# A change to a kernel

A Trainium2 kernel in raw Bass. Each change is traced through the code before it is run; then its result is given, and at the end why.

## The inputs

From the reference program:

~~~python
kernel_name = 'mk_cond_resid_d4_seqx_r4_5d671f'
~~~

The reference program's inputs, by name, type and shape:

~~~text
x: float32 [128, 64, 1024]
cond_128: float32 [128, 128]
fside_S_0: float32 [64]
L0_cond_weight: float32 [64, 16, 9]
L0_cond_c_weight: float32 [64, 128]
L1_cond_W0: float32 [128, 128]
L1_cond_b0: float32 [128]
L1_cond_W1: float32 [128, 128]
L1_cond_b1: float32 [128]
L1_cond_W2: float32 [128, 8]
L1_cond_b2: float32 [8]
L1_cond_weight: float32 [8, 64, 64, 1]
L1_cond_bias_k: float32 [8, 64]
L2_cond_W0: float32 [128, 128]
L2_cond_b0: float32 [128]
L2_cond_W1: float32 [128, 128]
L2_cond_b1: float32 [128]
L2_cond_W2: float32 [128, 8]
L2_cond_b2: float32 [8]
L2_cond_weight: float32 [8, 64, 64, 1]
L2_cond_bias_k: float32 [8, 64]
L3_cond_W0: float32 [128, 128]
L3_cond_b0: float32 [128]
L3_cond_W1: float32 [128, 128]
L3_cond_b1: float32 [128]
L3_cond_W2: float32 [128, 8]
L3_cond_b2: float32 [8]
L3_cond_weight: float32 [8, 64, 64, 1]
L3_cond_bias_k: float32 [8, 64]
~~~

## The kernel

This version passes the check below. Lines that stand in the diff are not repeated here, as marked.

~~~python
from contextlib import ExitStack
import numpy as np
import concourse.bass as bass
from concourse import mybir
F32 = mybir.dt.float32
F32R = mybir.dt.float32r
ALU = mybir.AluOpType
ACT = mybir.ActivationFunctionType
AX_X = mybir.AxisListType.X
B, C, L = 128, 64, 1024
G, CG = 4, 16
TAPS, PAD = 9, 4
# ... lines 13 to 18 stand in the diff
D = 128
K = 8
KR = K + 1
PARTS = 4
NL = 3
N = S * J
NH = C // 2
# ... lines 26 to 45 stand in the diff
        def sem(name):
            return ctx.enter_context(nc.semaphore(name))
# ... lines 48 to 70 stand in the diff
        recip = sb("recip", [B, NL])
        att = sb("att", [B, NL, K])
        att_pad = sb("att_pad", [B, NL, 128], F32R)
        att_parts = att_pad[:, :, 0:PARTS * KR].rearrange("b n (t k) -> b n t k", t=PARTS)
        att_t = sb("att_t", [128, NL, B], F32R)
        vrow = sb("vrow", [B, C])
# ... lines 77 to 89 stand in the diff
        a21_dup = sb("a21_dup", [128, 2, PR, G, 2, CG])
# ... lines 91 to 98 stand in the diff
        x_in = [sem("x_in0"), sem("x_in1")]
        stored = [sem("stored0"), sem("stored1")]
        ones_set, toep_set, zeros_set = sem("ones_set"), sem("toep_set"), sem("zeros_set")
        hid1_ps, hid1_set, hid2_ps, hid2_set = sem("hid1_ps"), sem("hid1_set"), sem("hid2_ps"), sem("hid2_set")
        c0_ps, c0_set = sem("c0_ps"), sem("c0_set")
        logit_ps, centred, exp_set, att_set = sem("logit_ps"), sem("centred"), sem("exp_set"), sem("att_set")
        softmax_chain, bias_chain = sem("softmax_chain"), sem("bias_chain")
# ... lines 106 to 126 stand in the diff
        block = ctx.enter_context(nc.Block())
        @block.sync
        def _(sp):
            def load(q, par):
                sp.dma_start(x_sb[:, par].rearrange("p g s j -> p (g s j)"),
                             x_h[bass.ds(q * 128, 128), :]).then_inc(x_in[par], 16)
            def store(q, par):
                sp.wait_ge(out_act, 2 * q + 2)
# ... lines 135 to 167 stand in the diff
            pool.wait_ge(parts_zero, 1)
            nc.gpsimd.memset(att_parts[:, :, 0::2, K:KR].bitcast(F32), 1.0).then_inc(parts_zero, 1)
# ... lines 170 to 219 stand in the diff
                              start=True, stop=True)
# ... lines 221 to 226 stand in the diff
                              a21_dup[:, par, pr].rearrange("p g r i -> p (g r i)"), a3_diag[:, par, pr, :],
                              start=True, stop=True)
# ... lines 229 to 236 stand in the diff
                v_hi, v_lo = y_hi[:, par, :, s, :], y_lo[:, par, :, s, :]
                o = mix_ps[s % 2][:, :].rearrange("p (h j) -> p h j", h=QP)
                mm(o, m_hi, v_hi, start=True, stop=False)
                mm(o, m_lo, v_hi, start=False, stop=False)
                mm(o, m_hi, v_lo, start=False, stop=True).then_inc(mix_done, 1)
            pe.wait_ge(net_in, 32)
            pe.wait_ge(ones_set, 2)
            for n in range(NL):
                last = mm(bank[4][:, B * n:B * n + B], w0[:, n, :], cond, start=True, stop=True)
            last.then_inc(hid1_ps, 1)
# ... lines 247 to 266 stand in the diff
                    pe.wait_ge(c0_set, 2)
                else:
                    pe.wait_ge(vcol_set, n)
                mm(bank[5][:, :], vcol[:], mixrow[:, n, :], start=True, stop=True).then_inc(prod_ps, 1)
            def bias_turn(n):
                pe.wait_ge(vrow_set, n + 1)
# ... lines 273 to 282 stand in the diff
            for t in range(NTAB):
                n, c = divmod(t, TG)
                if t >= len(t_bank):
                    pe.wait_ge(tab_act, t - len(t_bank) + 1)
                    pe.wait_ge(tab_dve, dve_banks(t - len(t_bank) + 1))
                for i in range(NG):
# ... lines 289 to 298 stand in the diff
                    bias_products(1)
                if t == BIAS_TURNS[1]:
                    bias_turn(1)
                if t == BIAS_PRODUCTS[1]:
                    bias_products(2)
# ... lines 304 to 309 stand in the diff
            mix(0, 0, 0)
            pe.wait_ge(vcol_set, NL)
            mix(0, 0, 1)
# ... lines 313 to 337 stand in the diff
                for pr in range(PR):
                    src = pair_ps[:, C * pr:C * pr + C].rearrange("p (g o i) -> p g o i", g=G, o=1)
                    nc.scalar.activation(a21_dup[:, par, pr], src.to_broadcast([128, G, 2, CG]),
                                         ACT.Copy).then_inc(a21_set, 1)
            def mix_high(q, par):
                act.wait_ge(mixf_set, 2 * q + 2)
                nc.scalar.activation(mix_hi[:, par].rearrange("p s n -> p (s n)"),
                                     mix_f[:].rearrange("p a r o -> p (a r o)"), ACT.Copy).then_inc(mixhi_set, 1)
            def finish(q, it, par, s):
                act.wait_ge(mix_done, 4 * q + s + 1)
                if s == 0:
                    wait(act, stored[par], 16 * it)
                nc.scalar.activation(out_sb[:, par, s, :], mix_ps[s % 2][:, :], ACT.Identity,
                                     bias=beta[:, bass.ds(S * q + s, 1)]).then_inc(out_act, 1)
            act.wait_ge(hid1_ps, 1)
# ... lines 353 to 373 stand in the diff
                for half in range(1 if shared(t) else 2):
                    src = t_bank[t % 3][C * half:C * half + C, :].rearrange("m (i p h) -> m p i h", i=NG, h=2)
                    at = NH * half + NG * c
                    for h in range(2):
                        last = nc.scalar.activation(table[n][C * h:C * h + C, :, at:at + NG],
                                                    src[:, :, :, h], ACT.Copy)
                last.then_inc(tab_act, 1)
# ... lines 381 to 426 stand in the diff
                for r in range(2):
                    nc.vector.tensor_scalar(mix_f[:, :, r, :], src, parity[:, r:r + 1], None,
                                            ALU.mult).then_inc(mixf_set, 1)
            def mix_low(q, par):
                dve.wait_ge(mixhi_set, q + 1)
                nc.vector.tensor_tensor(mix_lo[:, par].rearrange("p s n -> p (s n)"),
                                        mix_f[:].rearrange("p a r o -> p (a r o)"),
                                        mix_hi[:, par].rearrange("p s n -> p (s n)").bitcast(F32),
                                        ALU.subtract).then_inc(mixlo_set, 1)
            def finish(q, it, par, s):
                dve.wait_ge(mix_done, 4 * q + s + 1)
                if s == 1:
                    wait(dve, stored[par], 16 * it)
                nc.vector.tensor_scalar(out_sb[:, par, s, :], mix_ps[s % 2][:, :],
                                        beta[:, bass.ds(S * q + s, 1)], None, ALU.add).then_inc(out_dve, 1)
            def bias_sum(n):
                dve.wait_ge(prod_ps, n + 1)
                if n == 0:
                    dve.wait_ge(att_set, 1)
                for k in range(K):
                    if n + k:
                        dve.wait_ge(bias_chain, n * K + k)
                    ins = nc.vector.scalar_tensor_tensor(
                        out=vrow[:], in0=bank[5][:, C * k:C * k + C], scalar=att[:, n, k:k + 1], in1=vrow[:],
                        op0=ALU.mult, op1=ALU.add).then_inc(bias_chain, 1)
                dve.wait_ge(bias_chain, n * K + K)
                if n < NL - 1:
                    nc.vector.tensor_copy(top[:, 0:1], vrow[:, 0:1]).then_inc(vrow_set, 1)
# ... lines 455 to 474 stand in the diff
            dve.wait_ge(softmax_chain, 1)
            nc.vector.tensor_tensor(expo[:], logits, top[:].unsqueeze(2).to_broadcast([B, NL, K]),
                                    ALU.subtract).then_inc(centred, 1)
            dve.wait_ge(exp_set, 1)
            nc.vector.tensor_reduce(total[:], expo[:], AX_X, ALU.add).then_inc(softmax_chain, 1)
            dve.wait_ge(softmax_chain, 2)
            nc.vector.reciprocal(recip[:], total[:]).then_inc(softmax_chain, 1)
            dve.wait_ge(softmax_chain, 3)
            nc.vector.tensor_tensor(att[:], expo[:], recip[:].unsqueeze(2).to_broadcast([B, NL, K]),
                                    ALU.mult).then_inc(att_set, 1)
            dve.wait_ge(parts_zero, 2)
            dve.wait_ge(att_set, 1)
            twice = att[:].unsqueeze(2).to_broadcast([B, NL, 2, K])
            high = att_parts[:, :, 0::2, 0:K]
            nc.vector.tensor_copy(high, twice).then_inc(parts_set, 1)
# ... lines 490 to 499 stand in the diff
                src = t_bank[t % 3][C:2 * C, :].rearrange("m (i p h) -> m p i h", i=NG, h=2)
                at = NH + NG * c
                for h in range(2):
                    last = nc.vector.tensor_copy(table[n][C * h:C * h + C, :, at:at + NG], src[:, :, :, h])
                last.then_inc(tab_dve, 1)
            t_bank = [bank[4], bank[6], bank[7]]
# ... lines 506 to 561 stand in the diff
    eye = np.eye(C, dtype=f)
    def table_rows(w, m_is_out):
        w = np.concatenate([w, eye[None]])
        w = w if m_is_out else w.transpose(0, 2, 1)
        return w.reshape(KR, C, 2, NH).transpose(0, 3, 2, 1)
    def pack(parts, widths):
        parts = [np.asarray(parts[n]).reshape(-1, w) for n, w in widths.items()]
        rows = max(len(p) for p in parts)
        return np.concatenate([np.pad(p, ((0, rows - len(p)), (0, 0))) for p in parts], 1)
    ws = [a[p + "weight"].reshape(K, C, C) for p in mixes]
    net = {
        "cond": a["cond_128"].T,
        "w0": np.stack([a[p + "W0"] for p in mixes], 1),
        "w1": np.stack([a[p + "W1"] for p in mixes], 1),
        "w2": np.stack([a[p + "W2"] for p in mixes], 1),
# ... lines 577 to 589 stand in the diff
                                  biask[None]]),
        "mats": np.stack([table_rows(w, n == 0) for n, w in enumerate(ws)], 1).reshape(KR * CH, CW),
    }
    nc = bacc.Bacc("TRN2", target_bir_lowering=False, num_devices=1)
    sent, args = {}, []
    for name, v in arrays.items():
        v = np.ascontiguousarray(v)
        sent[f"in_{name}"] = v
        args.append(nc.dram_tensor(f"in_{name}", v.shape, mybir.dt.from_np(v.dtype), kind="ExternalInput").ap())
    args.append(nc.dram_tensor("out", (NQ * 128, S * QP * J), F32, kind="ExternalOutput").ap())
    cond_resid_kernel(nc, *args)
    got = run_bass_kernel_spmd(nc, [sent], core_ids=[0]).results[0]["out"]
    return got.reshape(NQ, G, 2, CG, S, QP, J).transpose(0, 4, 1, 3, 6, 5, 2).reshape(B, C, L)
~~~

## The check

Each version is built for the chip and then run in the instruction-level simulator with its race detector on. The run must end, and the outputs must be finite and agree with the reference within bounds. A version can fail by a data race, a semaphore race, a deadlock, NaN or inf, wrong values, a read of memory that it has not written, or a refusal by the build. The simulator fills memory that was never written with NaN and refuses most reads of bytes that still belong to an earlier tile.

## Change 1, to the kernel above

~~~diff
--- before.py
+++ after.py
@@ -13,6 +13,7 @@
 PH = 8
 J = L // PH
 QP = PH // 2
+JX = J + 1
 S = 4
 NQ = B // S
 PR = S // 2
@@ -26,20 +27,22 @@
 NG = 4
 TG = NH // NG
 NTAB = NL * TG
-BIAS_TURNS = (6, 14)
-BIAS_PRODUCTS = (8, 16)
+BIAS_TURNS = (5, 13)
+BIAS_PRODUCTS = (7, 15)
+CONV_AFTER = {3: (1, 0), 6: (1, 1), 9: (1, 2), 12: (1, 3), 16: (2, 0), 20: (2, 1)}
 CH = 12
 CW = NL * NH * 2 * C // CH
-NET = dict(cond=B, w0=NL * D, b01=2 * NL, cw=C, fcol=1, w1=NL * D, w2=NL * K, ident=128, parity=2)
+NET = dict(cond=B, w0=NL * D, b01=2 * NL, cw=C, fcol=1, w1=NL * D, w2=NL * K)
+KEPT = dict(ident=128, parity=2)
 ROW = dict(frow=C, b2=NL * K)
-TOEP = dict(toep=2 * G * QP * 32, eye_tap=QP * 32)
+TOEP = dict(toep=2 * G * 128, eye_tap=2 * 128)
 def columns(tile, widths):
     out, at = {}, 0
     for name, n in widths.items():
         out[name] = tile[:, at:at + n]
         at += n
     return out
-def cond_resid_kernel(nc, x_h, net_h, row_h, toep_h, mixrow_h, mats_h, out_h):
+def cond_resid_kernel(nc, x_h, net_h, kept_h, row_h, toep_h, mixrow_h, mats_h, out_h):
     with ExitStack() as ctx:
         def sb(name, shape, dt=F32):
             return ctx.enter_context(nc.sbuf_tensor(name, shape, dt))
@@ -48,23 +51,23 @@
         bank = [ctx.enter_context(nc.psum_tensor(f"bank{i}", [128, 512], F32)) for i in range(8)]
         conv_ps, mix_ps = bank[0:4], bank[4:6]
         pair_ps, comp_ps = bank[6], bank[7]
-        net = sb("net", [128, sum(NET.values())])
+        table = [sb(f"table{n}", [128, B // 2, C]) for n in range(NL)]
+        early = columns(table[2][:].rearrange("p b c -> p (b c)"), dict(net=sum(NET.values()), mixrow=NL * K * C))
+        net = early["net"]
+        mixrow = early["mixrow"][0:C + 1].rearrange("p (n m) -> p n m", n=NL)
+        kept = sb("kept", [128, sum(KEPT.values())])
         row = sb("row", [1, sum(ROW.values())])
-        toep_all = sb("toep_all", [128, sum(TOEP.values())])
         part = columns(net, NET)
-        cond, cw, ident, parity = part["cond"], part["cw"], part["ident"], part["parity"]
+        cond, cw = part["cond"], part["cw"]
+        ident, parity = columns(kept, KEPT).values()
         w0, w1, w2 = (part[n].rearrange("p (n m) -> p n m", n=NL) for n in ("w0", "w1", "w2"))
         b01 = part["b01"].rearrange("p (t n) -> p t n", t=2)
         fcol = part["fcol"][0:C, :]
         frow, b2 = columns(row, ROW).values()
-        toep, eye_tap = columns(toep_all, TOEP).values()
-        toep = toep.rearrange("p (d g h m) -> p d g h m", d=2, g=G, h=QP)
-        mixrow = sb("mixrow", [C + 1, NL, K * C])
-        mats_hi = sb("mats_hi", [KR * CH, CW], F32R)
+        toep_hi = sb("toep_hi", [128, 2, G, 128], F32R)
+        toep_lo = sb("toep_lo", [128, 2, G, 128], F32R)
         mixtab = sb("mixtab", [128, NL, NH, 2 * C], F32R)
         ones = sb("ones", [1, B])
-        hid1 = sb("hid1", [D, NL, B])
-        hid2 = sb("hid2", [D, NL, B])
         top = sb("top", [B, NL])
         expo = sb("expo", [B, NL, K])
         total = sb("total", [B, NL])
@@ -77,13 +80,20 @@
         vcol = sb("vcol", [C + 1, B])
         vdup = sb("vdup", [B, G, 2, CG])
         beta = sb("beta", [128, B])
-        table = [sb(f"table{n}", [128, B // 2, C]) for n in range(NL)]
-        x_sb = sb("x_sb", [128, 2, G, S, J])
+        x_sb = sb("x_sb", [128, 2, G, S, JX])
+        x_hi = sb("x_hi", [128, 2, G, S, JX], F32R)
+        x_lo = sb("x_lo", [128, 2, G, S, JX], F32R)
+        conv_sb = sb("conv_sb", [128, 2, G, N])
+        out_sb = sb("out_sb", [128, 2, S, QP * J])
+        y_sb, y_hi, y_lo = (mixtab[:, n].rearrange("p (r h s) j -> p r h s j", r=2, h=QP) for n in range(NL))
+        y_sb = y_sb.bitcast(F32)
         mats = x_sb[:, 1].rearrange("p g s j -> p (g s j)")[0:KR * CH, 0:CW]
-        y_hi = sb("y_hi", [128, 2, QP, S, J], F32R)
-        y_lo = sb("y_lo", [128, 2, QP, S, J], F32R)
-        out_sb = sb("out_sb", [128, 2, S, QP * J])
+        mats_hi = conv_sb[:, 1].rearrange("p g n -> p (g n)")[0:KR * CH, 0:CW].bitcast(F32R)
         mats_lo = out_sb[:, 0].rearrange("p s n -> p (s n)")[0:KR * CH, 0:CW].bitcast(F32R)
+        second = columns(out_sb[:, 1].rearrange("p s n -> p (s n)"), dict(TOEP, hid1=NL * B, hid2=NL * B))
+        toep, eye_tap = second["toep"], second["eye_tap"]
+        toep_all = out_sb[:, 1].rearrange("p s n -> p (s n)")[:, 0:sum(TOEP.values())]
+        hid1, hid2 = (second[n].rearrange("p (n b) -> p n b", n=NL) for n in ("hid1", "hid2"))
         a1_pair = sb("a1_pair", [128, 2, PR, C])
         a2_diag = sb("a2_diag", [128, 2, PR, 2 * C])
         a3_diag = sb("a3_diag", [128, 2, PR, 2 * C])
@@ -91,8 +101,8 @@
         mix_f = sb("mix_f", [128, S * G, 2, CG])
         mix_hi = sb("mix_hi", [128, 2, S, 128], F32R)
         mix_lo = sb("mix_lo", [128, 2, S, 128], F32R)
-        net_in, toep_in, mats_in, mixrow_in, tab_in = (
-            sem(n) for n in ("net_in", "toep_in", "mats_in", "mixrow_in", "tab_in"))
+        net_in, kept_in, toep_in, mats_in, mixrow_in, tab_in = (
+            sem(n) for n in ("net_in", "kept_in", "toep_in", "mats_in", "mixrow_in", "tab_in"))
         mats_hi_set, mats_lo_set, parts_zero, parts_set = (
             sem(n) for n in ("mats_hi_set", "mats_lo_set", "parts_zero", "parts_set"))
         mixtab_zero = sem("mixtab_zero")
@@ -106,21 +116,18 @@
         att_t_ps, att_t_set = sem("att_t_ps"), sem("att_t_set")
         prod_ps, vrow_set, vcol_ps, vcol_set = sem("prod_ps"), sem("vrow_set"), sem("vcol_ps"), sem("vcol_set")
         tab_ps, tab_act, tab_dve = sem("tab_ps"), sem("tab_act"), sem("tab_dve")
-        conv_done, hi_done, lo_done = sem("conv_done"), sem("hi_done"), sem("lo_done")
+        toep_hi_set, toep_lo_set = sem("toep_hi_set"), sem("toep_lo_set")
+        xhi_set, xlo_set, conv_done, conv_out = (sem(n) for n in ("xhi_set", "xlo_set", "conv_done", "conv_out"))
+        moved = [sem("moved0"), sem("moved1")]
+        yhi_set, ylo_set, a3_in = sem("yhi_set"), sem("ylo_set"), sem("a3_in")
         pair_in, a21_ps, a21_set, comp_done = sem("pair_in"), sem("a21_ps"), sem("a21_set"), sem("comp_done")
         mixf_set, mixhi_set, mixlo_set = sem("mixf_set"), sem("mixhi_set"), sem("mixlo_set")
         mix_done, out_act, out_dve = sem("mix_done"), sem("out_act"), sem("out_dve")
         def shared(t):
-            return t % 3 != 2
+            return t % 4 != 3
         def dve_banks(t):
             return sum(shared(u) for u in range(t))
         PEEL = 4
-        def steps(eng, step, first=0, last=NQ):
-            for q in range(first, PEEL):
-                step(q, q // 2, q % 2)
-            with eng.Fori(PEEL // 2, last // 2) as it:
-                for par in range(2):
-                    step(2 * it + par, it, par)
         def wait(eng, s, value):
             if not isinstance(value, int) or value > 0:
                 eng.wait_ge(s, value)
@@ -135,33 +142,57 @@
                 sp.wait_ge(out_dve, 2 * q + 2)
                 sp.dma_start(out_h[bass.ds(q * 128, 128), :],
                              out_sb[:, par].rearrange("p s n -> p (s n)")).then_inc(stored[par], 16)
-            sp.dma_start(net[:], net_h).then_inc(net_in, 16)
+            def move(q, par, g):
+                sp.wait_ge(conv_out, 4 * q + g + 1)
+                if g == 0:
+                    wait(sp, ylo_set, q - 1)
+                sp.dma_start(y_sb[32 * g:32 * g + 32, par].rearrange("p h s j -> p h (s j)"),
+                             conv_sb[:, par, g, :]).then_inc(moved[par], 16)
+            sp.dma_start(net, net_h).then_inc(net_in, 16)
+            sp.dma_start(kept[:], kept_h).then_inc(kept_in, 16)
             sp.dma_start(row[:], row_h).then_inc(net_in, 16)
-            sp.dma_start(toep_all[:], toep_h).then_inc(toep_in, 16)
+            sp.dma_start(toep_all, toep_h).then_inc(toep_in, 16)
+            sp.dma_start(mats, mats_h).then_inc(mats_in, 16)
             load(0, 0)
-            sp.dma_start(mats, mats_h).then_inc(mats_in, 16)
-            sp.dma_start(mixrow[:], mixrow_h).then_inc(mixrow_in, 16)
+            sp.dma_start(mixrow, mixrow_h).then_inc(mixrow_in, 16)
             sp.wait_ge(mixtab_zero, 2)
-            sp.wait_ge(zeros_set, 4)
-            for i, (src, ready) in enumerate(((mats_hi[:], mats_hi_set), (mats_lo, mats_lo_set))):
+            for i, (src, ready) in enumerate(((mats_hi, mats_hi_set), (mats_lo, mats_lo_set))):
                 sp.wait_ge(ready, 1)
                 for j in range(2):
                     rows = slice(KR * (2 * i + j), KR * (2 * i + j + 1))
                     dst = mixtab[rows].rearrange("k n c m -> k (n c m)").rearrange("k (c n) -> k c n", c=CH)
                     sp.dma_start(dst.bitcast(F32), src.bitcast(F32)).then_inc(tab_in, 16)
             load(1, 1)
-            def step(q, it, par):
-                sp.wait_ge(conv_done, 4 * q + 4)
-                load(q + 2, par)
-                if not isinstance(q, int) or q > 0:
-                    store(q - 1, 1 - par)
-            steps(sp, step, 0, NQ - 2)
+            sp.wait_ge(xhi_set, 1)
+            sp.wait_ge(xlo_set, 1)
+            load(2, 0)
+            sp.wait_ge(tab_ps, TG)
+            for g in range(G):
+                move(0, 0, g)
+            def step(q, par):
+                if not isinstance(q, int) or q + 2 < NQ:
+                    sp.wait_ge(xhi_set, q + 1)
+                    sp.wait_ge(xlo_set, q + 1)
+                    load(q + 2, par)
+                move(q, par, 0)
+                if not isinstance(q, int) or q >= 3:
+                    store(q - 3, 1 - par)
+                for g in range(1, G):
+                    move(q, par, g)
+            for q in range(1, PEEL):
+                step(q, q % 2)
+            with sp.Fori(PEEL // 2, NQ // 2 - 1) as it:
+                step(2 * it, 0)
+                step(2 * it + 1, 1)
+            step(NQ - 2, 0)
+            step(NQ - 1, 1)
             for q in range(NQ - 3, NQ):
                 store(q, q % 2)
             for par in range(2):
                 sp.wait_ge(stored[par], 16 * (NQ // 2))
         @block.gpsimd
         def _(pool):
+            nc.gpsimd.memset(mixtab[:, 1:].bitcast(F32), 0.0).then_inc(mixtab_zero, 1)
             nc.gpsimd.memset(ones[:], 1.0).then_inc(ones_set, 1)
             nc.gpsimd.memset(vcol[:], 1.0).then_inc(ones_set, 1)
             nc.gpsimd.memset(att_pad[:].bitcast(F32), 0.0).then_inc(parts_zero, 1)
@@ -170,50 +201,59 @@
             nc.gpsimd.memset(a2_diag[:], 0.0).then_inc(zeros_set, 1)
             nc.gpsimd.memset(a3_diag[:], 0.0).then_inc(zeros_set, 1)
             pool.wait_ge(zeros_set, 2)
-            nc.gpsimd.memset(mixtab[C // 2:C, 1:].bitcast(F32), 0.0).then_inc(zeros_set, 1)
-            pool.wait_ge(zeros_set, 3)
-            nc.gpsimd.memset(mixtab[C:, 1:].bitcast(F32), 0.0).then_inc(zeros_set, 1)
-            pool.wait_ge(zeros_set, 4)
-            pool.wait_ge(tab_act, NTAB)
-            pool.wait_ge(tab_dve, dve_banks(NTAB))
-            def step(q, it, par):
+            def lower_mats(q, par):
                 wait(pool, a21_ps, q - 1)
+                wait(pool, a3_in, 2 * q if not isinstance(q, int) or q > 1 else 0)
+                here = bass.ds(PR * q, PR)
+                wait(pool, pair_in, 3 * q)
+                nc.gpsimd.tensor_copy(a1_pair[:, par], table[0][:, here, :]).then_inc(pair_in, 1)
+                for h in range(2):
+                    rows = slice(C * h, C * h + C)
+                    pool.wait_ge(pair_in, 3 * q + h + 1)
+                    nc.gpsimd.tensor_copy(a2_diag[rows, par, :, C * h:C * h + C],
+                                          table[1][rows, here, :]).then_inc(pair_in, 1)
+            def upper_mats(q, par):
                 wait(pool, comp_done, q - 1)
+                pool.wait_ge(pair_in, 3 * q + 3)
                 here = bass.ds(PR * q, PR)
-                wait(pool, pair_in, 5 * q)
-                n = 0
-                nc.gpsimd.tensor_copy(a1_pair[:, par], table[0][:, here, :]).then_inc(pair_in, 1)
-                for t, diag in ((table[1], a2_diag), (table[2], a3_diag)):
-                    for h in range(2):
-                        rows = slice(C * h, C * h + C)
-                        pool.wait_ge(pair_in, 5 * q + n + 1)
-                        n += 1
-                        nc.gpsimd.tensor_copy(diag[rows, par, :, C * h:C * h + C],
-                                              t[rows, here, :]).then_inc(pair_in, 1)
-            steps(pool, step)
+                for h in range(2):
+                    rows = slice(C * h, C * h + C)
+                    wait(pool, a3_in, 2 * q + h)
+                    nc.gpsimd.tensor_copy(a3_diag[rows, par, :, C * h:C * h + C],
+                                          table[2][rows, here, :]).then_inc(a3_in, 1)
+            def tables_full(t):
+                pool.wait_ge(tab_act, t)
+                pool.wait_ge(tab_dve, dve_banks(t))
+            tables_full(2 * TG)
+            lower_mats(0, 0)
+            lower_mats(1, 1)
+            pool.wait_ge(pair_in, 6)
+            tables_full(NTAB)
+            upper_mats(0, 0)
+            upper_mats(1, 1)
+            def step(q, par):
+                lower_mats(q, par)
+                upper_mats(q, par)
+            for q in range(2, PEEL):
+                step(q, q % 2)
+            with pool.Fori(PEEL // 2, NQ // 2) as it:
+                step(2 * it, 0)
+                step(2 * it + 1, 1)
         @block.tensor
         def _(pe):
             mm = nc.tensor.matmul
-            def conv_own(q, it, par, qp):
-                if qp == 0:
-                    pe.wait_ge(x_in[par], 16 * it + 16)
-                wait(pe, hi_done, 4 * q + qp - 3)
-                wait(pe, lo_done, 4 * q + qp - 3)
-                for g in range(G):
-                    mm(conv_ps[qp][32 * g:32 * g + 32, :], toep[:, 0, g, qp, :],
-                       x_sb[:, par, g].rearrange("p s j -> p (s j)"), start=True, stop=False)
-            def conv_next(par, qp):
-                o = conv_ps[qp][:, :].rearrange("p (s j) -> p s j", s=S)
-                src, dst = (slice(0, J - 1), slice(1, J)) if qp < QP // 2 else (slice(1, J), slice(0, J - 1))
-                for g in range(G):
-                    last = mm(o[32 * g:32 * g + 32, :, dst], toep[:, 1, g, qp, :], x_sb[:, par, g, :, src],
-                              start=False, stop=True)
+            def conv(q, par, g):
+                if g == 0:
+                    pe.wait_ge(xhi_set, q + 1)
+                    pe.wait_ge(xlo_set, q + 1)
+                wait(pe, conv_out, 4 * q + g - 3)
+                o = conv_ps[g][:, :].rearrange("p (s j) -> p s j", s=S)
+                for i, (w, v) in enumerate(((toep_hi, x_hi), (toep_lo, x_hi), (toep_hi, x_lo))):
+                    for d in range(2):
+                        last = mm(o, w[:, d, g, :], v[:, par, g, :, d:d + J], start=i + d == 0, stop=i + d == 3)
                 last.then_inc(conv_done, 1)
-            def conv(q, it, par, qp):
-                conv_own(q, it, par, qp)
-                conv_next(par, qp)
             def compose_lower(q, par):
-                pe.wait_ge(pair_in, 5 * q + 5)
+                pe.wait_ge(pair_in, 3 * q + 3)
                 wait(pe, a21_set, 2 * q)
                 for pr in range(PR):
                     last = mm(pair_ps[:, C * pr:C * pr + C], a2_diag[:, par, pr, :], a1_pair[:, par, pr, :],
@@ -221,6 +261,7 @@
                 last.then_inc(a21_ps, 1)
             def compose_upper(q, par):
                 pe.wait_ge(a21_set, 2 * q + 2)
+                pe.wait_ge(a3_in, 2 * q + 2)
                 wait(pe, mixf_set, 2 * q)
                 for pr in range(PR):
                     last = mm(comp_ps[:, 128 * pr:128 * pr + 128],
@@ -229,8 +270,8 @@
                 last.then_inc(comp_done, 1)
             def mix(q, par, s):
                 if s == 0:
-                    pe.wait_ge(hi_done, 4 * q + 4)
-                    pe.wait_ge(lo_done, 4 * q + 4)
+                    pe.wait_ge(yhi_set, q + 1)
+                    pe.wait_ge(ylo_set, q + 1)
                     pe.wait_ge(mixlo_set, q + 1)
                 wait(pe, out_dve if s % 2 else out_act, 2 * q + s // 2)
                 m_hi, m_lo = mix_hi[:, par, s, :], mix_lo[:, par, s, :]
@@ -247,20 +288,20 @@
             mm(bank[5][:, 0:C], cond, cw, start=True, stop=False)
             mm(bank[5][:, 0:C], ones[:], frow, start=False, stop=True).then_inc(c0_ps, 1)
             mm(bank[6][0:C, 0:B], cw, cond, start=True, stop=True).then_inc(c0_ps, 1)
-            pe.wait_ge(toep_set, 1)
-            conv(0, 0, 0, 0)
             pe.wait_ge(hid1_set, NL)
             for n in range(NL):
                 last = mm(bank[7][:, B * n:B * n + B], w1[:, n, :], hid1[:, n, :], start=True, stop=True)
             last.then_inc(hid2_ps, 1)
-            conv(0, 0, 0, 1)
             pe.wait_ge(hid2_set, NL)
             for n in range(NL):
                 o = bank[4][:, K * n:K * n + K]
                 mm(o, hid2[:, n, :], w2[:, n, :], start=True, stop=False)
                 last = mm(o, ones[:], b2[:, K * n:K * n + K], start=False, stop=True)
             last.then_inc(logit_ps, 1)
-            conv(0, 0, 0, 2)
+            pe.wait_ge(toep_hi_set, 1)
+            pe.wait_ge(toep_lo_set, 1)
+            conv(0, 0, 0)
+            conv(0, 0, 1)
             def bias_products(n):
                 if n == 0:
                     pe.wait_ge(mixrow_in, 16)
@@ -273,10 +314,12 @@
                 nc.tensor.transpose(bank[5][0:C, 0:B], vrow[:], ident).then_inc(vcol_ps, 1)
             bias_products(0)
             pe.wait_ge(parts_set, 2)
+            pe.wait_ge(kept_in, 16)
             for n in range(NL):
                 last = nc.tensor.transpose(bank[7][:, B * n:B * n + B], att_pad[:, n, :].bitcast(F32), ident)
             last.then_inc(att_t_ps, 1)
-            conv(0, 0, 0, 3)
+            conv(0, 0, 2)
+            conv(0, 0, 3)
             pe.wait_ge(att_t_set, 1)
             pe.wait_ge(tab_in, 16 * PARTS)
             t_bank = [bank[4], bank[6], bank[7]]
@@ -289,10 +332,9 @@
                     last = mm(t_bank[t % 3][:, B * i:B * i + B], mixtab[:, n, NG * c + i, :], att_t[:, n, :],
                               start=True, stop=True)
                 last.then_inc(tab_ps, 1)
-                if t % 6 == 2:
-                    conv_own(1, 0, 1, t // 6)
-                if t % 6 == 5:
-                    conv_next(1, t // 6)
+                if t in CONV_AFTER:
+                    q, g = CONV_AFTER[t]
+                    conv(q, q % 2, g)
                 if t == BIAS_TURNS[0]:
                     bias_turn(0)
                 if t == BIAS_PRODUCTS[0]:
@@ -304,6 +346,8 @@
             pe.wait_ge(vrow_set, NL)
             nc.tensor.transpose(bank[5][:, 0:B], vdup[:].rearrange("b g r o -> b (g r o)"),
                                 ident).then_inc(vcol_ps, 1)
+            conv(2, 0, 2)
+            conv(2, 0, 3)
             compose_lower(0, 0)
             compose_upper(0, 0)
             compose_lower(1, 1)
@@ -313,25 +357,38 @@
             compose_upper(1, 1)
             mix(0, 0, 2)
             mix(0, 0, 3)
-            def step(q, it, par):
-                for qp in range(QP):
-                    conv(q, it, par, qp)
-                    if qp == 0:
-                        compose_lower(q, par)
-                    if qp == 2:
-                        compose_upper(q, par)
-                    mix(q - 1, 1 - par, qp)
-            steps(pe, step, 2)
+            def step(q, par):
+                for g in range(G):
+                    conv(q, par, g)
+                    if g == 0:
+                        compose_lower(q - 1, 1 - par)
+                    if g == 2:
+                        compose_upper(q - 1, 1 - par)
+                    mix(q - 2, par, g)
+            step(3, 1)
+            with pe.Fori(PEEL // 2, NQ // 2) as it:
+                step(2 * it, 0)
+                step(2 * it + 1, 1)
+            compose_lower(NQ - 1, 1)
+            for s in range(S // 2):
+                mix(NQ - 2, 0, s)
+            compose_upper(NQ - 1, 1)
+            for s in range(S // 2, S):
+                mix(NQ - 2, 0, s)
             for s in range(S):
                 mix(NQ - 1, 1, s)
         @block.scalar
         def _(act):
-            def y_high(q, par, qp):
-                act.wait_ge(conv_done, 4 * q + qp + 1)
-                if qp == 0:
-                    wait(act, mix_done, 4 * q - 4)
-                nc.scalar.activation(y_hi[:, par, qp], conv_ps[qp][:, :].rearrange("p (s j) -> p s j", s=S),
-                                     ACT.Copy).then_inc(hi_done, 1)
+            def x_high(q, it, par):
+                act.wait_ge(x_in[par], 16 * it + 16)
+                wait(act, conv_done, 4 * q - 4)
+                nc.scalar.activation(x_hi[:, par].rearrange("p g s j -> p (g s j)"),
+                                     x_sb[:, par].rearrange("p g s j -> p (g s j)"), ACT.Copy).then_inc(xhi_set, 1)
+            def conv_copy(q, it, par, g):
+                act.wait_ge(conv_done, 4 * q + g + 1)
+                if g == 0:
+                    wait(act, moved[par], 16 * G * it)
+                nc.scalar.activation(conv_sb[:, par, g, :], conv_ps[g][:, :], ACT.Copy).then_inc(conv_out, 1)
             def a21_copy(q, par):
                 act.wait_ge(a21_ps, q + 1)
                 wait(act, comp_done, q - 1)
@@ -353,21 +410,26 @@
             for n in range(NL):
                 nc.scalar.activation(hid1[:, n, :], bank[4][:, B * n:B * n + B], ACT.Gelu,
                                      bias=b01[:, 0, n:n + 1]).then_inc(hid1_set, 1)
+            act.wait_ge(toep_set, 1)
+            nc.scalar.activation(toep_hi[:].rearrange("p d g m -> p (d g m)"), toep,
+                                 ACT.Copy).then_inc(toep_hi_set, 1)
             act.wait_ge(hid2_ps, 1)
             for n in range(NL):
                 nc.scalar.activation(hid2[:, n, :], bank[7][:, B * n:B * n + B], ACT.Gelu,
                                      bias=b01[:, 1, n:n + 1]).then_inc(hid2_set, 1)
-            y_high(0, 0, 0)
             act.wait_ge(mats_in, 16)
-            nc.scalar.activation(mats_hi[:], mats, ACT.Copy).then_inc(mats_hi_set, 1)
+            nc.scalar.activation(mats_hi, mats, ACT.Copy).then_inc(mats_hi_set, 1)
+            x_high(0, 0, 0)
             act.wait_ge(centred, 1)
             nc.scalar.activation(expo[:], expo[:], ACT.Exp).then_inc(exp_set, 1)
-            y_high(0, 0, 1)
-            y_high(0, 0, 2)
+            conv_copy(0, 0, 0, 0)
+            conv_copy(0, 0, 0, 1)
             act.wait_ge(att_t_ps, 1)
             nc.scalar.activation(att_t[:], bank[7][:, 0:NL * B].rearrange("k (n b) -> k n b", n=NL),
                                  ACT.Copy).then_inc(att_t_set, 1)
-            y_high(0, 0, 3)
+            conv_copy(0, 0, 0, 2)
+            conv_copy(0, 0, 0, 3)
+            x_high(1, 0, 1)
             def table_bank(t):
                 n, c = divmod(t, TG)
                 act.wait_ge(tab_ps, t + 1)
@@ -381,46 +443,65 @@
             t_bank = [bank[4], bank[6], bank[7]]
             for t in range(NTAB):
                 table_bank(t)
-                if t % 6 == 0 and t:
-                    y_high(1, 1, t // 6 - 1)
+                if t - 1 in CONV_AFTER:
+                    q, g = CONV_AFTER[t - 1]
+                    conv_copy(q, q // 2, q % 2, g)
+                if t == TG:
+                    x_high(2, 1, 0)
                 if t - 1 in BIAS_TURNS:
                     act.wait_ge(vcol_ps, BIAS_TURNS.index(t - 1) + 1)
                     nc.scalar.activation(vcol[0:C, :], bank[5][0:C, 0:B], ACT.Copy).then_inc(vcol_set, 1)
-            y_high(1, 1, 3)
             a21_copy(0, 0)
+            conv_copy(2, 1, 0, 2)
+            conv_copy(2, 1, 0, 3)
             act.wait_ge(vcol_ps, NL)
             nc.scalar.activation(beta[:], bank[5][:, 0:B], ACT.Copy).then_inc(vcol_set, 1)
+            x_high(3, 1, 1)
             mix_high(0, 0)
             a21_copy(1, 1)
             act.wait_ge(vcol_set, NL)
             finish(0, 0, 0, 0)
             mix_high(1, 1)
             finish(0, 0, 0, 2)
-            def step(q, it, par, itm):
-                y_high(q, par, 0)
-                a21_copy(q, par)
-                finish(q - 1, itm, 1 - par, 0)
-                y_high(q, par, 1)
-                y_high(q, par, 2)
-                mix_high(q, par)
-                finish(q - 1, itm, 1 - par, 2)
-                y_high(q, par, 3)
-            for q in range(2, PEEL):
-                step(q, q // 2, q % 2, (q - 1) // 2)
-            with act.Fori(PEEL // 2, NQ // 2) as it:
-                step(2 * it, it, 0, it - 1)
-                step(2 * it + 1, it, 1, it)
+            def step(q, it, par, it_next):
+                conv_copy(q, it, par, 0)
+                if not isinstance(q, int) or q + 1 < NQ:
+                    x_high(q + 1, it_next, 1 - par)
+                a21_copy(q - 1, 1 - par)
+                finish(q - 2, it - 1, par, 0)
+                conv_copy(q, it, par, 1)
+                conv_copy(q, it, par, 2)
+                mix_high(q - 1, 1 - par)
+                finish(q - 2, it - 1, par, 2)
+                conv_copy(q, it, par, 3)
+            step(3, 1, 1, 2)
+            with act.Fori(PEEL // 2, NQ // 2 - 1) as it:
+                step(2 * it, it, 0, it)
+                step(2 * it + 1, it, 1, it + 1)
+            step(NQ - 2, NQ // 2 - 1, 0, NQ // 2 - 1)
+            step(NQ - 1, NQ // 2 - 1, 1, NQ // 2)
+            a21_copy(NQ - 1, 1)
+            finish(NQ - 2, NQ // 2 - 1, 0, 0)
+            mix_high(NQ - 1, 1)
+            finish(NQ - 2, NQ // 2 - 1, 0, 2)
             finish(NQ - 1, NQ // 2 - 1, 1, 0)
             finish(NQ - 1, NQ // 2 - 1, 1, 2)
         @block.vector
         def _(dve):
-            def y_low(q, par, qp):
-                dve.wait_ge(hi_done, 4 * q + qp + 1)
-                if qp == 0:
-                    wait(dve, mix_done, 4 * q - 4)
-                nc.vector.tensor_tensor(y_lo[:, par, qp].rearrange("p s j -> p (s j)"), conv_ps[qp][:, :],
-                                        y_hi[:, par, qp].rearrange("p s j -> p (s j)").bitcast(F32),
-                                        ALU.subtract).then_inc(lo_done, 1)
+            def x_low(q, par):
+                dve.wait_ge(xhi_set, q + 1)
+                wait(dve, conv_done, 4 * q - 4)
+                nc.vector.tensor_tensor(x_lo[:, par].rearrange("p g s j -> p (g s j)"),
+                                        x_sb[:, par].rearrange("p g s j -> p (g s j)"),
+                                        x_hi[:, par].rearrange("p g s j -> p (g s j)").bitcast(F32),
+                                        ALU.subtract).then_inc(xlo_set, 1)
+            def y_split(q, it, par):
+                dve.wait_ge(moved[par], 16 * G * it + 16 * G)
+                wait(dve, mix_done, 4 * q - 4)
+                v, hi, lo = (t[:, par].rearrange("p h s j -> p (h s j)") for t in (y_sb, y_hi, y_lo))
+                nc.vector.tensor_copy(hi, v).then_inc(yhi_set, 1)
+                dve.wait_ge(yhi_set, q + 1)
+                nc.vector.tensor_tensor(lo, v, hi.bitcast(F32), ALU.subtract).then_inc(ylo_set, 1)
             def mix_full(q):
                 dve.wait_ge(comp_done, q + 1)
                 src = comp_ps[:, 0:S * C].rearrange("p (a o) -> p a o", o=CG)
@@ -455,20 +536,23 @@
                 else:
                     src = vrow[:].rearrange("b (g o i) -> b g o i", g=G, o=1)
                     nc.vector.tensor_copy(vdup[:], src.to_broadcast([B, G, 2, CG])).then_inc(vrow_set, 1)
-            nc.vector.memset(mixtab[C // 2:C, 0].bitcast(F32), 0.0).then_inc(mixtab_zero, 1)
-            nc.vector.memset(mixtab[C:, 0].bitcast(F32), 0.0).then_inc(mixtab_zero, 1)
+            nc.vector.memset(mixtab[:, 0].bitcast(F32), 0.0).then_inc(mixtab_zero, 1)
             dve.wait_ge(toep_in, 16)
-            own = toep[:, 0].rearrange("p g h m -> p g (h m)")
-            nc.vector.tensor_tensor(own, own, eye_tap.unsqueeze(1).to_broadcast([128, G, QP * 32]),
-                                    ALU.add).then_inc(toep_set, 1)
+            taps = toep.rearrange("p (d g m) -> p d g m", d=2, g=G)
+            eyes = eye_tap.rearrange("p (d o m) -> p d o m", d=2, o=1)
+            nc.vector.tensor_tensor(taps, taps, eyes.to_broadcast([128, 2, G, 128]), ALU.add).then_inc(toep_set, 1)
             dve.wait_ge(c0_ps, 2)
             nc.vector.tensor_copy(vrow[:], bank[5][:, 0:C]).then_inc(c0_set, 1)
             dve.wait_ge(ones_set, 2)
             nc.vector.tensor_scalar(vcol[0:C, :], bank[6][0:C, 0:B], fcol, None, ALU.add).then_inc(c0_set, 1)
-            y_low(0, 0, 0)
+            dve.wait_ge(toep_hi_set, 1)
+            nc.vector.tensor_tensor(toep_lo[:].rearrange("p d g m -> p (d g m)"), toep,
+                                    toep_hi[:].rearrange("p d g m -> p (d g m)").bitcast(F32),
+                                    ALU.subtract).then_inc(toep_lo_set, 1)
             dve.wait_ge(mats_hi_set, 1)
-            nc.vector.tensor_tensor(mats_lo, mats, mats_hi[:].bitcast(F32),
+            nc.vector.tensor_tensor(mats_lo, mats, mats_hi.bitcast(F32),
                                     ALU.subtract).then_inc(mats_lo_set, 1)
+            x_low(0, 0)
             logits = bank[4][:, 0:NL * K].rearrange("b (n k) -> b n k", n=NL)
             dve.wait_ge(logit_ps, 1)
             nc.vector.tensor_reduce(top[:], logits, AX_X, ALU.max).then_inc(softmax_chain, 1)
@@ -490,10 +574,8 @@
             dve.wait_ge(parts_set, 1)
             nc.vector.tensor_tensor(att_parts[:, :, 1::2, 0:K], twice, high.bitcast(F32),
                                     ALU.subtract).then_inc(parts_set, 1)
-            y_low(0, 0, 1)
-            y_low(0, 0, 2)
             bias_sum(0)
-            y_low(0, 0, 3)
+            x_low(1, 1)
             def table_bank(t):
                 n, c = divmod(t, TG)
                 dve.wait_ge(tab_ps, t + 1)
@@ -506,56 +588,64 @@
             for t in range(NTAB):
                 if shared(t):
                     table_bank(t)
-                if t % 6 == 0 and t:
-                    y_low(1, 1, t // 6 - 1)
+                if t == TG + 1:
+                    x_low(2, 0)
                 if t - 1 in BIAS_PRODUCTS:
                     bias_sum(BIAS_PRODUCTS.index(t - 1) + 1)
-            y_low(1, 1, 3)
+            y_split(0, 0, 0)
+            x_low(3, 1)
             mix_full(0)
             mix_low(0, 0)
             dve.wait_ge(vcol_set, NL)
             finish(0, 0, 0, 1)
+            y_split(1, 0, 1)
             mix_full(1)
             mix_low(1, 1)
             finish(0, 0, 0, 3)
-            def step(q, it, par, itm):
-                y_low(q, par, 0)
-                y_low(q, par, 1)
-                finish(q - 1, itm, 1 - par, 1)
-                mix_full(q)
-                y_low(q, par, 2)
-                mix_low(q, par)
-                y_low(q, par, 3)
-                finish(q - 1, itm, 1 - par, 3)
-            for q in range(2, PEEL):
-                step(q, q // 2, q % 2, (q - 1) // 2)
-            with dve.Fori(PEEL // 2, NQ // 2) as it:
+            def step(q, it, par, it_prev):
+                if not isinstance(q, int) or q + 1 < NQ:
+                    x_low(q + 1, 1 - par)
+                finish(q - 2, it - 1, par, 1)
+                y_split(q - 1, it_prev, 1 - par)
+                mix_full(q - 1)
+                mix_low(q - 1, 1 - par)
+                finish(q - 2, it - 1, par, 3)
+            step(3, 1, 1, 1)
+            with dve.Fori(PEEL // 2, NQ // 2 - 1) as it:
                 step(2 * it, it, 0, it - 1)
                 step(2 * it + 1, it, 1, it)
+            step(NQ - 2, NQ // 2 - 1, 0, NQ // 2 - 2)
+            step(NQ - 1, NQ // 2 - 1, 1, NQ // 2 - 1)
+            y_split(NQ - 1, NQ // 2 - 1, 1)
+            mix_full(NQ - 1)
+            mix_low(NQ - 1, 1)
+            finish(NQ - 2, NQ // 2 - 1, 0, 1)
+            finish(NQ - 2, NQ // 2 - 1, 0, 3)
             finish(NQ - 1, NQ // 2 - 1, 1, 1)
             finish(NQ - 1, NQ // 2 - 1, 1, 3)
 def toeplitz(weight):
     w = weight.reshape(G, CG, CG, TAPS)
-    out = np.zeros((CG, PH, 2, G, QP, 2, CG), weight.dtype)
+    out = np.zeros((CG, PH, 2, G, 2, CG, QP), weight.dtype)
     for p in range(PH):
         for n in range(PH):
-            for side in range(2):
-                shift = 0 if side == 0 else (-PH if n < PH // 2 else PH)
-                tap = p + shift - n + PAD
+            for d in range(2):
+                tap = p + PH * d - n
                 if 0 <= tap < TAPS:
-                    out[:, p, side, :, n // 2, n % 2, :] = w[:, :, :, tap].transpose(2, 0, 1)
-    return out.reshape(128, 2, G, QP, 2 * CG)
+                    out[:, p, d, :, n % 2, :, n // 2] = w[:, :, :, tap].transpose(2, 0, 1)
+    return out.reshape(128, 2, G, 128)
 def kernel(**inputs):
     import concourse.bacc as bacc
     from concourse.bass_utils import run_bass_kernel_spmd
     a = {k: np.asarray(v) for k, v in inputs.items()}
     f = np.float32
     mixes = [f"L{n}_cond_" for n in (1, 2, 3)]
-    x = a["x"].reshape(NQ, S, G, CG, J, PH).transpose(0, 3, 5, 2, 1, 4).reshape(NQ * 128, G * N)
-    eye_tap = np.zeros((CG, PH, QP, 2, CG), f)
+    x = np.pad(a["x"], ((0, 0), (0, 0), (PAD, PH - PAD)))
+    x = x.reshape(NQ, S, G, CG, JX, PH).transpose(0, 3, 5, 2, 1, 4).reshape(NQ * 128, G * S * JX)
+    eye_tap = np.zeros((CG, PH, 2, 2, CG, QP), f)
     for c in range(CG):
-        for p in range(PH):
-            eye_tap[c, p, p // 2, p % 2, c] = 1
+        for n in range(PH):
+            d, p = divmod(n + PAD, PH)
+            eye_tap[c, p, d, n % 2, c, n // 2] = 1
     parity = np.zeros((G, 2, CG, 2), f)
     parity[:, 0, :, 0] = 1
     parity[:, 1, :, 1] = 1
@@ -577,13 +667,12 @@
         "b01": np.stack([np.stack([a[p + b] for p in mixes], 1) for b in ("b0", "b1")], 1),
         "cw": a["L0_cond_c_weight"].T,
         "fcol": a["fside_S_0"],
-        "ident": np.eye(128, dtype=f),
-        "parity": parity,
     }
     biask = np.stack([a[p + "bias_k"].reshape(K * C) for p in mixes])
     arrays = {
         "x": x,
         "net": pack(net, NET),
+        "kept": pack({"ident": np.eye(128, dtype=f), "parity": parity}, KEPT),
         "row": pack({"frow": a["fside_S_0"], "b2": np.concatenate([a[p + "b2"] for p in mixes])}, ROW),
         "toep": pack({"toep": toeplitz(a["L0_cond_weight"]), "eye_tap": eye_tap}, TOEP),
         "mixrow": np.concatenate([np.stack([w.transpose(2, 0, 1).reshape(C, K * C) for w in ws], 1),
~~~

### Trace

1. Hunks in order.
- Constants: `JX = 129`; bias turns move to (5, 13) and products to (7, 15); `CONV_AFTER` is added; NET is split into NET and KEPT; TOEP is 1024 + 256 columns.
- Buffers: `net`/`mixrow` live in table[2]; `mats_hi` in conv_sb[:,1]; `mats_lo` in out_sb[:,0]; toep/hid1/hid2 in out_sb[:,1]; y_sb/y_hi/y_lo in mixtab.
- Semaphores: kept_in, toep_hi_set/lo_set, xhi/xlo_set, conv_out, moved[2], yhi/ylo_set and a3_in. `shared` becomes `t % 4 != 3`.
- SP: `move` DMAs, and the store comes three iterations late.
- Pool: whole-row memset; `lower_mats` and `upper_mats` are split, with separate table waits.
- PE: F32R conv into bank g, a shifted pipeline, and `compose_lower` waiting on pair_in 3q+3.
- ACT/DVE: x splits, conv_copy, y_split, and new loop orders.
- Host: padded x, new Toeplitz and eye layouts, and a `kept` array.

2. Does SBUF fit? Bytes per partition: tables 49152, x_sb/x_hi/x_lo 3*16512 = 49536, conv_sb 16384, out_sb 16384, mixtab 49152, toep hi/lo 8192. These give 188800. Then a1 1024, a2+a3 4096, a21 2048, mix_f 2048, mix_hi/lo 8192 bring it to 206208. kept 520, row 352, ones 512, five small softmax tiles 228, att_pad+att_t 3072, vrow 256, vcol 512, vdup 512, beta 512 bring it to 212684. The Trainium skill's SBUF page leaves about 208 KiB (212992) after the DMA scratch. It fits with little to spare, and rounding each small tile to 32 bytes still fits.

3. Alias sizes. NET is 128+384+6+64+1+384+24 = 991, and with mixrow's 1536 makes 2527 of table[2]'s 4096 columns. TOEP 1280 + 384 + 384 = 2048 is exactly out_sb[:,1]. mats is 108 x 1024, inside 2064 and 2048. mixtab[:, n] has 32 = 2*4*4 rows of 128. All views divide.

4. Host layout. Padded input is 8(j+d)+p and output is 8j+n, so tap = p+8d-n, as coded. The identity tap is `divmod(n + PAD, PH)`, which matches. Columns are (r, o, h), so a conv row is 4*(r,o)+h. `move` reads 128 rows of 512 into 32 partitions by 4 h by 512, in the same element order, with the destination's h step inside a partition. The values agree.

5. Does table[2] overwrite net or mixrow too early? Its first write is t=16, after tab_ps 17. PE issues `bias_products(2)` after t=15 and before the t=16 matmuls, and matmuls complete in program order. fcol's DVE read precedes c0_set 2, which PE waits for. Safe.

6. Are mixtab aliases free? `move(0,0,g)` follows `sp.wait_ge(tab_ps, TG)`, so rows for n=0 are consumed. y_split(0) writes y_lo columns 0..15 of n=2, used by t=16..19, and DVE had already waited for tab_ps 23. y_split(1) writes columns 16..31, including t=23's 28..31; mix_full(0) first waited for comp_done 1, which PE posts after t=23. Closed.

7. x and conv slots. x_high(q) waits conv_done 4q-4, the end of conv q-2; PE had already waited xlo_set q-1 there, so DVE's read is covered too. For q=3 the value is 8; q=16 gives 60; q=31 gives 120. conv(q,g) waits conv_out 4q+g-3, the previous copy of that bank. Loads q+2 wait for both splits at q+1.

8. moved[par]: four DMAs share it, but DVE waits for the full total: 64 for q=0, 128 for q=2. The next group's first conv_copy waits 64*it, so groups do not mix. `ylo_set >= q-1` frees y_sb before reuse.

9. Deadlock? SP step 3 needs xhi/xlo 4 (prologue), conv_out 13 (ACT step 3, first item) and ylo 2 (y_split(1)), then stores 0. ACT's finish(2) in step 4 needs stored[0] 16, so that is available. In the middle, q=16: store(13) follows move(16,0,0), which needs ylo 15; DVE gives that in step 16 after finish(14,1), whose buffer needs store(12) from SP step 15. At the end, steps 30 and 31 skip loads and step 31 skips x_high/x_low; stores 29..31 follow. No cycle.

10. Pool: `tables_full(2 * TG)` waits tab_act 16 and tab_dve 12, then lower_mats(0) raises pair_in to 3. Tables 0 and 1 are complete, so its SBUF reads are sound. Table 2 is read only after `tables_full(NTAB)`.

11. What did the old `pe.wait_ge(pair_in, 5 * q + 5)` also cover? Pool had then waited for tab_act 24 and all of tab_dve, so PE's first write into `pair_ps` was after every table-bank read. Now compose_lower(0,0) waits only pair_in 3, which implies tab_act 16. `wait(pe, a21_set, 0)` emits nothing.

12. pair_ps = bank[6] = t_bank[1]. The last table turn there is t=22 (22 % 3 = 1). It is shared: ACT reads partitions 0..63 and DVE 64..127, ending in tab_act 23 and the DVE count for t=22, 17. compose_lower(0,0) writes columns 0..127 across all partitions.

13. Does another PE wait cover t=22? In the table loop, t=23 waits tab_act 21 and dve_banks(21) = 16. `vrow_set >= 3` comes from DVE bias_sum(2) at t=16. conv(2,0,2) and conv(2,0,3) wait conv_out 7 and 8, posted by ACT at t=10 and t=13. None reaches t=22 on ACT or DVE. The twelve intervening conv matmuls add time but no order. The PSUM page requires guarding by bank and quadrant.

14. Bank 7: compose_upper(0,0) waits a21_set 2, posted after ACT's whole table loop, and a3_in 2, posted after Pool saw all tables. This is ordered, and so are the mixes into banks 4 and 5 that follow it.

15. Forecast: layout, space and the steady loops hold. The fault is the first `compose_lower`, writing bank 6 with nothing ordering it after ACT's and DVE's t=22 reads. The missing order holds on every schedule, so the race detector should report a data race there.

Verdict before the run: it fails with a data race (chance of passing: 7 in 100).

### Result

The version failed with a data race.

~~~text
PsumBankConflict: PSUM bank conflict (core 0): DVE READ(bank6) and the earlier PE WRITE(bank6) both use PSUM bank 6, partitions 64-95, and nothing orders them: the earlier instruction is PE instruction #193 and engine DVE is only synchronized with PE instructions through #175.
Prior Instruction I-688 :  PE Matmult wait:S[pair_in]>=3 out=[dt.float32@bank6_set:[[512, 128], [1, 64]]] in=[dt.float32@a1_pair_set:[[256, 128], [1, 64]], dt.float32@a2_diag_set:[[512, 128], [1, 128]]] start_tensor_calc=True stop_tensor_calc=True tile_size=(128, 128) tile_position=(0, 0) 
Current Instruction I-1525 : DVE TensorCopy wait:S[tab_ps]>=23 out=[dt.float32@table2_set+56:[[4096, 64], [64, 64], [1, 4]]] in=[dt.float32@bank6_set+32768:[[512, 64], [2, 64], [128, 4]]] 
~~~

## Trying a fix

Steps 11 to 13 found it: I-688 is `compose_lower(0, 0)`, behind only `pair_in>=3`; I-1525 is DVE's t=22 read of bank6, behind `tab_ps>=23`, writing table2 from column 56. DVE's count after t=22 is 18, not 17. PE needs both final table counts.

~~~diff
--- before.py
+++ after.py
@@ -349,4 +349,6 @@
             conv(2, 0, 2)
             conv(2, 0, 3)
+            pe.wait_ge(tab_act, NTAB)
+            pe.wait_ge(tab_dve, dve_banks(NTAB))
             compose_lower(0, 0)
             compose_upper(0, 0)
~~~

The waits are for 24 and 18, the final counts, so every table-bank read precedes the first write to `pair_ps`. Both readers reach those counts on work PE has already issued: ACT's `a21_copy(0, 0)` and DVE's `y_split(0, 0, 0)` come after their table loops, so no cycle forms. No space is added. The remaining risk is a second fault in the later aliases or steady loops, which the first one may have hidden. Chance of passing: 84 in 100.

The patched version passed the check.

The pass bears out that PE lacked order behind the readers of bank 6. The message names DVE, and the code shows the same gap for ACT; the two waits were not tried apart. The pass shows no second fault in the simulator; the patched version was not run on a chip. The two waits cure the race. "PE needs both final table counts" is too strong: bank 6 needs `tab_act` 23, and 24 also waits for ACT's copy of turn 23 from bank 7. That gives up the overlap of `compose_lower(0, 0)` with that copy.

## Why change 1 failed

The rule is the one on the Trainium skill's PSUM page: order two engines' accesses by bank and quadrant. Before the change, Pool waited for `NTAB` turns before it raised any `pair_in`, so PE's wait on `pair_in` freed the bank too. A chip could be harmed: an overlap raises `PSUM_COLLISION` and spoils reads, and an early write replaces table values not yet read.

The trace in hindsight. Steps 11 to 13 decided it: the lost Pool wait, bank 6, and no later PE wait that reaches turn 22.

Step 12 is false in "the DVE count for t=22, 17": turns 0 to 22 less 3, 7, 11, 15 and 19 give 18.

Step 9 is false in "DVE gives that in step 16 after finish(14,1)". `ylo_set` 15 comes from `y_split(14)` in DVE step 15, after `finish(13,1)`, which needs `store(11)` from SP step 14. It does not wait for `store(12)`. The step's no-cycle conclusion survives.

The patched version keeps the layout and the steady loops, so its pass supports the space, alias and deadlock conclusions in the simulator.

To carry over. When a wait on a producer is split or weakened so that work starts earlier, list every PSUM bank and SBUF buffer that the old wait also freed. For a reused bank, check that each other engine's last access, read or write, to the quadrants touched is still ordered before the new access. For a reused SBUF buffer, check that each engine's last access and every DMA's access to the same bytes is still ordered before the new write.
